# Reordering of Vector-engine work: the feature-map step inside the attention chunk routine, and the order of the routing-weight steps

A Trainium2 kernel in raw Bass, reviewed for correctness before it was run.

## The reference

~~~python
import numpy as np
import jax
import jax.numpy as jnp
def _softmax(x, axis=-1):
    return jax.nn.softmax(x, axis=axis)
def _gelu(x):
    return jax.nn.gelu(x, approximate=True)
def _silu(x):
    return jax.nn.silu(x)
def _sigmoid(x):
    return jax.nn.sigmoid(x)
def _layernorm(x, axis=-1, eps=1e-05):
    m = jnp.mean(x, axis=axis, keepdims=True)
    v = jnp.var(x, axis=axis, keepdims=True)
    return (x - m) / jnp.sqrt(v + eps)
def _scatter_add(tgt, idx, src, axis=0):
    return tgt.at[idx].add(src)
def _segment_sum(src, seg, n):
    return jax.ops.segment_sum(src, seg, n)
kernel_name = 'mk_seq_postln_d1_jaxref_r8_343fdb'
def setup_inputs(seed: int=0):
    np.random.seed(seed)
    _w = jnp.asarray
    def _L0_attn_setup():
        import jax, jax.numpy as jnp
        import numpy as np
        NUM_HEADS = 16
        HIDDEN = 128
        HEAD_DIM = HIDDEN // NUM_HEADS
        B, L = (2, 256)
        key = jax.random.key(seed)
        ks = jax.random.split(key, 5)
        scale = 1.0 / np.sqrt(HIDDEN)
        return {'x': jax.random.normal(ks[0], (B, L, HIDDEN), dtype=jnp.float32), 'Wq': jax.random.normal(ks[1], (HIDDEN, HIDDEN), dtype=jnp.float32) * scale, 'Wk': jax.random.normal(ks[2], (HIDDEN, HIDDEN), dtype=jnp.float32) * scale, 'Wv': jax.random.normal(ks[3], (HIDDEN, HIDDEN), dtype=jnp.float32) * scale, 'Wo': jax.random.normal(ks[4], (HIDDEN, HIDDEN), dtype=jnp.float32) * scale}
    _L0_attn_in = _L0_attn_setup()
    def _L0_ffn_setup():
        import jax, jax.numpy as jnp
        import numpy as np
        B, L, D = (2, 128, 128)
        HID, E, K = (256, 8, 2)
        key = jax.random.key(seed)
        ks = jax.random.split(key, 4)
        std = 0.02
        return {'x': jax.random.normal(ks[0], (B, L, D), dtype=jnp.float32), 'router_scale': jnp.ones((D,), dtype=jnp.float32), 'router_w': jax.random.normal(ks[1], (D, E), dtype=jnp.float32) * std, 'gating_w': jax.random.normal(ks[2], (E, 2, HID, D), dtype=jnp.float32) * std, 'linear_w': jax.random.normal(ks[3], (E, HID, D), dtype=jnp.float32) * std, 'per_expert_scale': jnp.ones((E,), dtype=jnp.float32)}
    _L0_ffn_in = _L0_ffn_setup()
    _d = {'L0_attn_x': _L0_attn_in['x'], 'L0_attn_Wq': _L0_attn_in['Wq'], 'L0_attn_Wk': _L0_attn_in['Wk'], 'L0_attn_Wv': _L0_attn_in['Wv'], 'L0_attn_Wo': _L0_attn_in['Wo'], 'L0_ffn_router_scale': _L0_ffn_in['router_scale'], 'L0_ffn_router_w': _L0_ffn_in['router_w'], 'L0_ffn_gating_w': _L0_ffn_in['gating_w'], 'L0_ffn_linear_w': _L0_ffn_in['linear_w'], 'L0_ffn_per_expert_scale': _L0_ffn_in['per_expert_scale']}
    _x0 = _d['L0_attn_x']
    _d['L0_attn_x'] = jax.random.normal(jax.random.fold_in(jax.random.key(seed), 1), (1, 2048, 128), dtype=_x0.dtype)
    del _x0
    return _d
def reference(L0_attn_x, L0_attn_Wq, L0_attn_Wk, L0_attn_Wv, L0_attn_Wo, L0_ffn_router_scale, L0_ffn_router_w, L0_ffn_gating_w, L0_ffn_linear_w, L0_ffn_per_expert_scale):
    def _L0_attn_ref(x, Wq, Wk, Wv, Wo):
        import jax, jax.numpy as jnp
        import numpy as np
        NUM_HEADS = 16
        HIDDEN = 128
        HEAD_DIM = HIDDEN // NUM_HEADS
        B, L = (2, 256)
        b, l, _ = x.shape
        q = (x @ Wq.T).reshape(b, l, NUM_HEADS, HEAD_DIM)
        k = (x @ Wk.T).reshape(b, l, NUM_HEADS, HEAD_DIM)
        v = (x @ Wv.T).reshape(b, l, NUM_HEADS, HEAD_DIM)
        q = jax.nn.elu(q) + 1.0
        k = jax.nn.elu(k) + 1.0
        kv = jnp.einsum('blhd,blhe->blhde', k, v)
        kv_cumsum = jnp.cumsum(kv, axis=1)
        k_cumsum = jnp.cumsum(k, axis=1)
        out = jnp.einsum('blhd,blhde->blhe', q, kv_cumsum)
        normalizer = jnp.clip(jnp.einsum('blhd,blhd->blh', q, k_cumsum), 1e-06, None)
        out = out / normalizer[..., None]
        out = out.reshape(b, l, HIDDEN)
        return out @ Wo.T
    def _L0_ffn_ref(x, router_scale, router_w, gating_w, linear_w, per_expert_scale):
        import jax, jax.numpy as jnp
        import numpy as np
        B, L, D = (2, 128, 128)
        HID, E, K = (256, 8, 2)
        d = x.shape[-1]
        var = jnp.mean(jnp.square(x), axis=-1, keepdims=True)
        r_in = x * jax.lax.rsqrt(var + 1e-06)
        r_in = r_in * jax.lax.rsqrt(jnp.array(d, dtype=r_in.dtype)) * router_scale
        logits = jnp.dot(r_in, router_w).astype(jnp.float32)
        probs = jax.nn.softmax(logits, axis=-1)
        _, top_k_idx = jax.lax.top_k(logits, K)
        indicator = jax.nn.one_hot(top_k_idx, probs.shape[-1], dtype=probs.dtype)
        gate_weights = indicator.sum(axis=-2) * probs
        renorm = jnp.sum(gate_weights, axis=-1, keepdims=True)
        renorm = jnp.where(renorm > 0.0, renorm, 1.0)
        weights = probs / renorm
        top_k_w = jnp.take_along_axis(weights, top_k_idx, axis=-1)
        combine = jnp.einsum('blke,blk->ble', indicator, top_k_w)
        combine = combine * per_expert_scale
        gate0 = jnp.einsum('bld,ehd->bleh', x, gating_w[:, 0])
        gate1 = jnp.einsum('bld,ehd->bleh', x, gating_w[:, 1])
        act = jax.nn.gelu(gate0) * gate1
        out = jnp.einsum('bleh,ehd,ble->bld', act, linear_w, combine)
        return out.astype(x.dtype)
    x = L0_attn_x
    x = _layernorm(x + _L0_attn_ref(x, L0_attn_Wq, L0_attn_Wk, L0_attn_Wv, L0_attn_Wo), axis=-1)
    x = _layernorm(x + _L0_ffn_ref(x, L0_ffn_router_scale, L0_ffn_router_w, L0_ffn_gating_w, L0_ffn_linear_w, L0_ffn_per_expert_scale), axis=-1)
    return x
_drawn_inputs = setup_inputs
def setup_inputs(seed=0):
    import zlib
    import numpy as np
    out = dict(_drawn_inputs(seed))
    spreads = {'L0_ffn_router_scale': (1.0, 0.6), 'L0_ffn_per_expert_scale': (1.0, 0.6)}
    factors = {'L0_attn_Wq': 3.459,
     'L0_ffn_router_w': 8.0,
     'L0_ffn_gating_w': 8.0,
     'L0_ffn_linear_w': 8.0}
    for name, (base, spread) in spreads.items():
        noise = np.random.default_rng([zlib.crc32(name.encode()), seed]).standard_normal(out[name].shape)
        drawn = base * np.exp(spread * noise) if base else spread * noise
        out[name] = jnp.asarray(drawn.astype(out[name].dtype))
    for name, factor in factors.items():
        out[name] = (out[name] * factor).astype(out[name].dtype)
    return out
~~~

## The kernel before

This version passed the check below.

Parts that the change does not touch are left out, as marked.

~~~python
from contextlib import ExitStack
import concourse.bass as bass
from concourse import mybir
from concourse.alu_op_type import AluOpType as ALU
F32 = mybir.dt.float32
F32R = mybir.dt.float32r
BF16 = mybir.dt.bfloat16
I32 = mybir.dt.int32
U32 = mybir.dt.uint32
ACT = mybir.ActivationFunctionType
AX = mybir.AxisListType
P = 128
D = 128
T = 2048
CHUNKS = T // P
GROUP = 4
GROUPS = CHUNKS // GROUP
PAIR = 2
PAIRS = CHUNKS // PAIR
PE_PAIRS = (3, 5, 6, 7)
POOL_PAIRS = (1, 2, 4)
V_PAIR = PAIRS - 1
H, HD = 16, 8
HE = HD + 1
KV = H * HE * HD
HEADS = [(0, 6), (6, 12), (12, 16)]
E, K, HID = 8, 2, 256
HB = HID // P
REGION = T + P
SPARE = E * REGION
BUFS = 8
FULL = T * K // P
TILES = FULL + E - 1
ROUNDS, REST = divmod(TILES, BUFS)
NSPARE = TILES - FULL
PADS = E + NSPARE
ROW = D + 2
LN_EPS, RMS_EPS, DEN_MIN = 1e-5, 1e-6, 1e-6
BELOW = -3.0e38
CONST = {}
# ... lines 41 to 45 left out
NCONST = _at
class Steps:
    def __init__(self, eng, sem):
        self.eng, self.sem, self.base, self.n = eng, sem, 0, 0
    def start(self, base):
        self.base, self.n = base, 0
    def ready(self, last=0):
        self.eng.wait_ge(self.sem, self.base + self.n - last)
    def did(self, ins):
        ins.then_inc(self.sem, 1)
# ... lines 56 to 59 left out
def build(nc, xT, x, wqkv, wo, rw, rscale, pes, gate_w, lin_w, consts, out):
    zbuf = nc.dram_tensor("zbuf", (SPARE + NSPARE * P, ROW), F32, kind="Internal").ap()
    both = nc.dram_tensor("both", (K * T + PADS * P, D), F32, kind="Internal").ap()
    with ExitStack() as ctx:
        def sb(name, shape, dt=F32):
            return ctx.enter_context(nc.sbuf_tensor(name, shape, dt))
        def bank(name, shape):
            return ctx.enter_context(nc.psum_tensor(name, shape, F32))
        def sem(name):
            return ctx.enter_context(nc.semaphore(name))
        C = sb("C", [P, NCONST])
# ... lines 71 to 77 left out
        w_r = sb("w_r", [P, E])
        pes_b = sb("pes_b", [P, E])
        w_g = sb("w_g", [P, E, 2 * HID])
        w_l = sb("w_l", [P, E * HB * D])
# ... lines 82 to 113 left out
        R = {n: sb("r_" + n, [P, GROUP, E]) for n in ("eq1", "key1", "rest", "eq2", "key2")}
        R1 = {n: sb("r_" + n, [P, GROUP]) for n in ("m1", "k1", "m2", "k2", "gap", "dlog", "elog", "esum")}
        ind = sb("ind", [P, GROUP * E], BF16)
        stri_b = sb("stri_b", [P, P], BF16)
        ones_b = sb("ones_b", [P, P], BF16)
        ind12 = sb("ind12", [P, K, GROUP, E])
        R["ind1"], R["ind2"] = ind12[:, 0], ind12[:, 1]
        pe12 = sb("pe12", [P, K, GROUP, E])
        pe_of = sb("pe_of", [P, K, GROUP])
        w12 = sb("w12", [P, K, GROUP])
        base = sb("base", [P, E])
        pos12 = sb("pos12", [P, K, GROUP, E])
# ... lines 126 to 157 left out
        B = [bank(f"bank{i}", [P, 512]) for i in range(8)]
# ... lines 159 to 208 left out
        dlog_done = sem("dlog_done")
        elog_done = sem("elog_done")
        ind_done = sem("ind_done")
        rank_done = sem("rank_done")
        rank_used = sem("rank_used")
# ... lines 214 to 253 left out
        def total_of(g):
            c = slice(PAIR * g, PAIR * g + PAIR)
            return sum_ps[g].rearrange("p (c d) -> p c d", d=D) if g in PE_PAIRS else s2[:, c, :]
        def exists(g, m):
            return not isinstance(g, int) or 0 <= GROUP * g + m < CHUNKS
        def groups(eng, step, start=lambda g: None):
            for m in range(-2, 2):
                step(0, m, None)
            for m in range(2, 6):
                step(0, m, None)
            for g in range(1, GROUPS - 1):
                start(g)
# ... lines 266 to 289 left out
        def _(sp):
# ... lines 291 to 296 left out
            sp.dma_start(w_rs[:, :], rscale).then_inc(rs_loaded, 16)
            sp.dma_start(pes_b[:, :], pes).then_inc(wr_loaded, 16)
            sp.dma_start(xs[:, :, :], x.rearrange("(c p) d -> p c d", p=P)).then_inc(x_loaded, 16)
            def load(g):
# ... lines 301 to 359 left out
        def _(pool):
# ... lines 361 to 367 left out
            def outer(g, m):
                n, s = GROUP * g + m, m % GROUP
                pool.wait_ge(phi_done, n + 1)
                after(pool, pre_done, 3 * (n - GROUP + 1))
                a = v1[:, s, :].rearrange("p (h e) -> p h e", e=HE).unsqueeze(3).to_broadcast([P, H, HE, HD])
                b = qk[:, s, D:2 * D].rearrange("p (h d) -> p h d", d=HD).unsqueeze(2).to_broadcast([P, H, HE, HD])
                pool.tensor_tensor(kv[:, s, :].rearrange("p (h e d) -> p h e d", e=HE, d=HD), a, b,
                                   ALU.mult).then_inc(kv_done, 1)
            def roots(g):
                pool.wait_ge(vare_done, g + 1)
                pool.tensor_tensor(root[:, g], vare[:, g],
                                   const("half").rearrange("p (k c) -> p k c", k=2), ALU.pow).then_inc(root_done, 1)
            def scatter(g, part=range(GROUP)):
                pool.wait_ge(route_done, g + 1)
                for j in part:
                    for r in range(K):
                        pool.indirect_dma_start(
                            zbuf, bass.IndirectOffsetOnAxis(ap=slot[:, g, r, j:j + 1].bitcast(U32), axis=0),
                            rows[:, GROUP * g + j, r, :], None).then_inc(scattered, 16)
            def step(g, m, route):
                if route == 0:
                    if g >= 2:
                        scatter(g - 2, (0,))
                    roots(g - 1)
                if exists(g, m + 2):
                    outer(g, m + 2)
                if route == 0 and g >= 2:
# ... lines 395 to 397 left out
            for m in range(-2, 2):
                step(0, m, None)
            for g in range(GROUPS):
                for m in range(2, 6):
                    step(g, m, m - 2 if g else None)
            last = GROUPS - 1
            roots(last)
            scatter(last - 1)
            scatter(last)
            def place(k, b):
                pool.wait_ge(yout_done, k + 1)
                pool.sem_inc(scatter_go, 1)
                pool.indirect_dma_start(
                    both, bass.IndirectOffsetOnAxis(ap=zin[:, b, D + 1:D + 2].bitcast(U32), axis=0),
                    yout[:, b, :], None).then_inc(placed[b], 16)
            with pool.Fori(0, ROUNDS) as i:
                for b in range(BUFS):
# ... lines 415 to 417 left out
            def power(g):
                c = slice(PAIR * g, PAIR * g + PAIR)
                pool.wait_ge(fvar_done, g + 1)
                pool.tensor_tensor(frs[:, c], fvar[:, c], const("half")[:, 0:PAIR], ALU.pow).then_inc(frs_done, 1)
            def add(g):
                c = slice(PAIR * g, PAIR * g + PAIR)
                pool.wait_ge(pl_loaded[g], 16)
                pool.tensor_tensor(s1[:, c, :], pl[:, c, 0, :], pl[:, c, 1, :], ALU.add).then_inc(s1_done, 1)
            for g in range(PAIRS + 2):
                if g in POOL_PAIRS:
                    add(g)
                if g >= 2:
                    power(g - 2)
        @block.tensor
        def _(pe):
# ... lines 433 to 458 left out
            def turn_o(g, m):
                n = GROUP * g + m
                pe.wait_ge(o_done, n + 1)
                pe.wait_ge(qT_done, n + 2 if exists(g, m + 1) else CHUNKS)
                pe.transpose(oT_ps, o[:, m % 2, :], const("ident")).then_inc(oTp_done, 1)
            def put_out(g, m):
# ... lines 465 to 496 left out
            def ranks(g):
                pe.wait_ge(ind_done, g + 1)
                if g:
                    pe.wait_ge(rank_used, g)
                pe.matmul(rank_ps, const("ones")[0:1, :],
                          base[0:1, :].unsqueeze(1).to_broadcast([1, GROUP + 1, E]), start=True, stop=False)
                n = GROUP * E
                pe.matmul(rank_ps[:, 0:n], stri_b[:, :], ind[:, :], start=False, stop=False)
# ... lines 505 to 514 left out
            def step(g, m, route):
                if route == 2:
                    if exists(g, m - 1):
                        prefix(g, m - 1)
                    if exists(g, m + 2):
                        project(g, m + 2)
                    pe.wait_ge(qT_done, GROUP * g + m if exists(g, m - 1) else CHUNKS)
                    turn_z(g - 1)
                    if exists(g, m - 1):
                        state(g, m - 1)
                    pe.wait_ge(y_used, GROUP * g + m - 2 if exists(g, m - 3) else CHUNKS)
                    logits(g - 1)
                    if exists(g, m - 2):
                        turn_o(g, m - 2)
                        pe.wait_ge(lgs_done, g)
                        put_out(g, m - 2)
                    return
                first = isinstance(g, int) and g == 0 and m == 1
                if exists(g, m + 2) and not first:
                    project(g, m + 2)
                if isinstance(g, int) and g == 0 and m == -1:
                    clear_state()
                if exists(g, m - 1):
                    prefix(g, m - 1)
                if first:
                    project(g, m + 2)
                if exists(g, m - 2):
                    turn_o(g, m - 2)
                if route == 3 and exists(g, m - 1):
                    pe.wait_ge(o_done, GROUP * g + m - 1)
                    ranks(g - 1)
                    pe.wait_ge(rank_used, g)
                if exists(g, m - 1):
                    state(g, m - 1)
                if exists(g, m - 2):
                    if isinstance(g, int) and g == 0 and m == 2:
                        pe.wait_ge(set_up, 5)
                        pe.wait_ge(wr_loaded, 32)
                        pe.wait_ge(x_loaded, 16)
                    put_out(g, m - 2)
                if route == 3 and not exists(g, m - 1):
                    ranks(g - 1)
            groups(pe, step)
            last = GROUPS - 1
            turn_last_z()
            last_logits()
            ranks(last)
            expert = [pe.alloc_register(f"expert{b}") for b in range(4)]
            def look_up(k, b):
# ... lines 564 to 610 left out
        def _(ac):
# ... lines 612 to 644 left out
            def normalise(g, chunks=range(GROUP)):
                ac.wait_ge(shift_done, g + 1)
                ac.wait_ge(root_done, g + 1)
                for i in chunks:
                    c = GROUP * g + i
                    ac.activation(rows[:, c, :, 0:D],
                                  y[:, c % (2 * GROUP), :].unsqueeze(1).to_broadcast([P, K, D]), ACT.Identity,
                                  bias=shift[:, c:c + 1], scale=root[:, g, 0, i:i + 1]).then_inc(z_done, 1)
            def copy_zT(g):
# ... lines 654 to 658 left out
                    ac.wait_ge(zTp_done, GROUPS + half)
                    ac.copy(zT[:, chunks, :].rearrange("p c t -> p (c t)"),
                            turned[:, chunks.start * P:chunks.stop * P]).then_inc(zT_done, 1)
            def copy_logits(g):
                ac.wait_ge(lg_done, g + 1)
                ac.copy(lgs[:, :, :].rearrange("p c e -> p (c e)"), lg_ps).then_inc(lgs_done, 1)
            def exp_logits(g):
                ac.wait_ge(dlog_done, g + 1)
                ac.activation(R1["elog"][:, :], R1["dlog"][:, :], ACT.Exp).then_inc(elog_done, 1)
            def split_weights(i):
                ac.wait_ge(wg_loaded[i], 16)
                for e in range(i * E // GROUP, (i + 1) * E // GROUP):
                    ac.copy(w_hi[:, e, :], w_g[:, e, :]).then_inc(w_hi_done, 1)
            ac.preload_act_table_set("exp_and_others")
            ac.wait_ge(pool_set_up, 1)
            def step(g, m, route):
                if route == 1:
                    if exists(g, m - 1):
                        copy_qT(g, m - 1)
                    if exists(g, m - 2):
                        copy_oT(g, m - 2)
                    normalise(g - 1)
                    if exists(g, m + 2):
                        inputs(g, m + 2)
                elif route == 2:
                    if exists(g, m - 1):
                        copy_qT(g, m - 1)
                    copy_zT(g - 1)
                    if exists(g, m + 2):
                        inputs(g, m + 2)
                    copy_logits(g - 1)
                    if exists(g, m - 2):
                        copy_oT(g, m - 2)
                else:
                    if exists(g, m + 2):
                        inputs(g, m + 2)
                    if exists(g, m - 1):
                        copy_qT(g, m - 1)
                    if exists(g, m - 2):
                        copy_oT(g, m - 2)
                if route == 0:
                    spread(g - 1)
                if route == 3 and is_last(g):
                    spread(g, (2,))
                if exists(g, m - 2):
                    copy_y(g, m - 2)
                if route == 2:
                    exp_logits(g - 1)
                    if is_last(g):
                        spread(g, (0, 1))
                if route == 3:
                    if is_last(g):
                        spread(g, (3,))
                if isinstance(g, int) and g == 0 and m >= 2:
                    split_weights(m - 2)
            groups(ac, step)
            last = GROUPS - 1
            ahead = range(GROUP // 2)
            normalise(last, ahead)
            copy_last_zT()
            copy_logits(last)
            exp_logits(last)
            ac.preload_act_table_set("gelu_apprx_tanh_and_others")
            def split_zin(k, b, rnd):
                ac.wait_ge(zinTp_done, k + 1)
                ac.copy(zin_hi[:, b % 2, :], zinT_ps[b % 2][:, 0:P]).then_inc(zin_hi_done, 1)
            def gelu_gate(k, b, rnd):
                ac.wait_ge(gate_done, k + 1)
                ac.activation(gelu[:, b % 2, :], gate_ps[b % 2][:, 0:HID], ACT.Gelu_apprx_tanh).then_inc(gelu_done, 1)
            def copy_actT(k, b, rnd):
                ac.wait_ge(actTp_done, k + 1)
                ac.copy(actT[:, b % 2, :, :].rearrange("p h t -> p (h t)"), actT_ps[b % 2][:, 0:HID])\
                  .then_inc(actT_done, 1)
            tiles(ac, (0, split_zin), (1, gelu_gate), (2, copy_actT))
            for g in range(V_PAIR):
                ac.wait_ge(fshift_done, g + 1)
                ac.wait_ge(frs_done, g + 1)
                for j in range(PAIR):
                    i = PAIR * g + j
                    ac.activation(res[:, i, :], total_of(g)[:, j, :], ACT.Identity, bias=fshift[:, i:i + 1],
                                  scale=frs[:, i:i + 1]).then_inc(res_done, 1)
        @block.vector
        def _(ve):
            st = Steps(ve, dve_steps)
            ve.memset(zero[:, :], 0.0).then_inc(set_up, 1)
            ve.wait_ge(c_loaded, 16)
            ve.tensor_copy(stri_b[:, :], const("stri")).then_inc(set_up, 1)
            ve.tensor_copy(ones_b[:, :], const("ones")).then_inc(set_up, 1)
            ve.tensor_copy(rows[:, :, :, D + 1].bitcast(I32),
                           const("tok").rearrange("p (c r) -> p c r", r=K)).then_inc(set_up, 1)
            ve.wait_ge(wr_loaded, 32)
            ve.wait_ge(scattered, 16)
            ve.wait_ge(rs_loaded, 16)
            ve.tensor_scalar(w_r[:, :], w_r0[:, :], w_rs[:, 0:1], None, ALU.mult).then_inc(set_up, 1)
            st.chain(ve.tensor_copy(base[:, :], const("ebase")))
            def heads(t, n=H):
                return t.rearrange("p (h e) -> p h e", e=HE)
            def features(g, m):
                n, s = GROUP * g + m, m % GROUP
                ve.wait_ge(act_in, 3 * (n + 1))
                after(ve, state_done, n - GROUP + 1)
                after(ve, kv_done, n - GROUP + 1)
                ve.scalar_tensor_tensor(out=qk[:, s, :], in0=eqk[:, m % 2, :], scalar=1.0, in1=rqk[:, m % 2, :],
                                        op0=ALU.min, op1=ALU.add).then_inc(phi_done, 1)
            def mask_state(g, m):
                n = GROUP * g + m
                if isinstance(g, int) and n < 1:
                    ve.wait_ge(state_zero, 1)
                else:
                    ve.wait_ge(state_done, n)
                after(ve, inter_done, n - 1)
                ve.tensor_tensor(state_m[:, m % 2, :], state_ps, const("block"), ALU.mult).then_inc(state_used, 1)
            def attend(g, m, between):
                n, s = GROUP * g + m, m % GROUP
                q = qk[:, s, 0:D].rearrange("p (h d) -> p h d", d=HD)
                for b, (h0, h1) in enumerate(HEADS):
                    ve.wait_ge(pre_done, 3 * n + b + 1)
                    if b == 0:
                        after(ve, summed, n)
                    nh = h1 - h0
                    cols = nh * HE * HD
                    ve.tensor_tensor(
                        prod[:, h0 * HE * HD:h1 * HE * HD].rearrange("p (h e d) -> p h e d", e=HE, d=HD),
                        pre_ps[b][:, 0:cols].rearrange("p (h e d) -> p h e d", e=HE, d=HD),
                        q[:, h0:h1, :].unsqueeze(2).to_broadcast([P, nh, HE, HD]), ALU.mult).then_inc(pre_used, 1)
                    between(b)
                ve.wait_ge(pre_used, 3 * (n + 1))
                after(ve, inter_used, n)
                ve.tensor_reduce(num[:, :], prod[:, :].rearrange("p (c d) -> p c d", d=HD), AX.X,
                                 ALU.add).then_inc(summed, 1)
                between(3)
                if exists(g, m + 1):
                    mask_state(g, m + 1)
                between(4)
                ve.wait_ge(inter_done, n + 1)
                ve.wait_ge(summed, n + 1)
                after(ve, o_done, n)
                ve.tensor_tensor(inter_ps, inter_ps, num[:, :], ALU.add).then_inc(inter_used, 1)
                if exists(g, m + 3):
                    features(g, m + 3)
                between(5)
                ve.wait_ge(inter_used, n + 1)
                ve.tensor_scalar(den[:, :], heads(inter_ps)[:, :, HD], DEN_MIN, None, ALU.max).then_inc(den_done, 1)
                between(6)
                ve.wait_ge(den_done, n + 1)
                ve.reciprocal(rden[:, :], den[:, :]).then_inc(rden_done, 1)
                between(7)
                ve.wait_ge(rden_done, n + 1)
                after(ve, oTp_done, n - 1)
                ve.tensor_tensor(o[:, m % 2, :].rearrange("p (h d) -> p h d", d=HD), heads(inter_ps)[:, :, 0:HD],
                                 rden[:, :].unsqueeze(2).to_broadcast([P, H, HD]), ALU.mult).then_inc(o_done, 1)
                between(8)
            def by_token(t):
                return t.unsqueeze(2).to_broadcast([P, GROUP, E])
            def by_rank(t):
                return t.unsqueeze(1).to_broadcast([P, K, GROUP, E])
            def tt(out, a, b, op, last=0):
                st.ready(last)
                st.did(ve.tensor_tensor(out, a, b, op))
            def ts(out, a, s1, s2, op0, op1=None, last=0):
                st.ready(last)
                st.did(ve.tensor_scalar(out, a, s1, s2, op0) if op1 is None else
                       ve.tensor_scalar(out, a, s1, s2, op0, op1))
            def reduce(out, a, op, last=0):
                st.ready(last)
                st.did(ve.tensor_reduce(out, a, AX.X, op))
            def inverse(out, a, last=0):
                st.ready(last)
                st.did(ve.reciprocal(out, a))
            def copy(out, a, last=0):
                st.ready(last)
                st.did(ve.tensor_copy(out, a))
            desc = const("desc").rearrange("p (c e) -> p c e", e=E)
            A = {n: t[:, :, :] for n, t in R.items()} | {n: t[:, :] for n, t in R1.items()}
            def cols(g):
                return slice(GROUP * g, GROUP * g + GROUP)
            def mean(g, a, b):
                ve.wait_ge(y_used, GROUP * g + b)
                c = slice(GROUP * g + a, GROUP * g + b)
                ve.tensor_scalar(negm[:, c], ysum[:, c], -1.0 / D, None, ALU.mult).then_inc(negm_done, 1)
            def mean_and_variance(g, i):
                if i == 1:
                    mean(g, 0, GROUP)
                if i == 4:
                    ve.wait_ge(ssq_done, GROUP * g + GROUP)
                    ts(vare[:, g, 0], ssq[:, cols(g)], 1.0 / D, LN_EPS, ALU.mult, ALU.add)
                if i == 5:
                    inverse(vrec[:, :], vare[:, g, 0])
                if i == 6:
                    tt(vrel[:, :], ssq[:, cols(g)], vrec[:, :], ALU.mult)
                if i == 7:
                    st.ready()
                    ve.tensor_scalar(vare[:, g, 1], vrel[:, :], D * RMS_EPS, None, ALU.add)\
                      .then_inc(vare_done, 1)
            def shifts_of(g):
                ve.wait_ge(root_done, g + 1)
                ve.wait_ge(negm_done, g + 2 if is_last(g) else g + 1)
                ve.tensor_tensor(shift[:, cols(g)], negm[:, cols(g)], root[:, g, 0], ALU.mult)\
                  .then_inc(shift_done, 1)
            def choose(g, i):
                logit = lgs[:, :, :]
                if i == 3:
                    ve.wait_ge(lgs_done, g + 1)
                    reduce(A["m1"], logit, ALU.max)
                if i == 4:
                    tt(A["eq1"], logit, by_token(A["m1"]), ALU.is_equal)
                    tt(A["key1"], A["eq1"], desc, ALU.mult)
                if i == 5:
                    reduce(A["k1"], A["key1"], ALU.max)
                    tt(A["ind1"], desc, by_token(A["k1"]), ALU.is_equal)
                if i == 6:
                    st.ready()
                    st.did(ve.scalar_tensor_tensor(out=A["rest"], in0=A["ind1"], scalar=BELOW, in1=logit,
                                                   op0=ALU.mult, op1=ALU.add))
                    reduce(A["m2"], A["rest"], ALU.max)
                if i == 7:
                    tt(A["eq2"], A["rest"], by_token(A["m2"]), ALU.is_equal)
                    tt(A["key2"], A["eq2"], desc, ALU.mult)
                if i == 8:
                    reduce(A["k2"], A["key2"], ALU.max)
                    tt(A["ind2"], desc, by_token(A["k2"]), ALU.is_equal)
                    tt(A["gap"], A["m2"], A["m1"], ALU.subtract, last=1)
                    st.ready(1)
                    ve.tensor_tensor(ind[:, :].rearrange("p (c e) -> p c e", e=E), A["ind1"], A["ind2"],
                                     ALU.add).then_inc(ind_done, 1)
                    st.ready()
                    ve.tensor_tensor(A["dlog"], A["gap"], root[:, g, 1], ALU.mult).then_inc(dlog_done, 1)
            def weigh_and_place(g, i):
                if i == 0:
                    tt(pe12[:, :, :, :], pes_b[:, :].unsqueeze(1).unsqueeze(1).to_broadcast([P, K, GROUP, E]),
                       ind12[:, :, :, :], ALU.mult)
                if i == 1:
                    reduce(pe_of[:, :, :], pe12[:, :, :, :], ALU.add)
                if i == 2:
                    ve.wait_ge(rank_done, g + 1)
                    tt(pos12[:, :, :, :],
                       by_rank(rank_ps[:, 0:GROUP * E].rearrange("p (c e) -> p c e", e=E)), ind12[:, :, :, :],
                       ALU.mult, last=1)
                    st.ready()
                    ve.tensor_copy(base[:, :], rank_ps[:, GROUP * E:]).then_inc(rank_used, 1)
                if i == 3:
                    ve.wait_ge(elog_done, g + 1)
                    ts(A["esum"], A["elog"], 1.0, None, ALU.add)
                if i == 4:
                    inverse(w12[:, 0], A["esum"])
                if i == 5:
                    tt(w12[:, 1], w12[:, 0], A["elog"], ALU.mult)
                if i == 6:
                    tt(rows[:, cols(g), :, D].rearrange("p c r -> p r c"), w12[:, :, :], pe_of[:, :, :], ALU.mult)
                if i == 7:
                    st.ready()
                    ve.tensor_reduce(slot[:, g], pos12[:, :, :, :], AX.X, ALU.max).then_inc(route_done, 1)
            behind = range(GROUP // 2, GROUP)
            def normalise_behind():
                g = GROUPS - 1
                ve.wait_ge(shift_done, GROUPS)
                for i in behind:
                    c = GROUP * g + i
                    ve.tensor_scalar(rows[:, c, :, 0:D],
                                     y[:, c % (2 * GROUP), :].unsqueeze(1).to_broadcast([P, K, D]),
                                     root[:, g, 0, i:i + 1], shift[:, c:c + 1], ALU.mult, ALU.add)\
                      .then_inc(v_z_done, 1)
            def centre(g, i):
                if i == 0:
                    shifts_of(g)
            parts = (mean_and_variance, centre, choose, weigh_and_place)
            def step(g, m, route):
                def between(i):
                    if route == 2 and i == 5 and is_last(g):
                        mean(g, 0, GROUP - 1)
                    if route is not None:
                        parts[route](g - 1, i)
                if exists(g, m - 1):
                    attend(g, m - 1, between)
                else:
                    if exists(g, m + 2):
                        features(g, m + 2)
                    if isinstance(g, int) and g == 0 and m == 0:
                        mask_state(0, 0)
                    for i in range(9):
                        if route == 3 and i == 2:
                            mean(g, GROUP - 1, GROUP)
                        if route == 3 and i == 5:
                            mean_and_variance(g, 4)
                        if route == 3 and i == 6:
                            mean_and_variance(g, 5)
                            mean_and_variance(g, 6)
                            mean_and_variance(g, 7)
                        if route == 3 and i == 8:
                            shifts_of(g)
                            normalise_behind()
                        between(i)
            groups(ve, step)
            last = GROUPS - 1
            for part in parts[2:]:
                for i in range(9):
                    part(last, i)
            ve.wait_ge(rank_used, GROUPS)
            ve.tensor_copy(cnt_i[:, :], base[:, :]).then_inc(cnt_done, 1)
            st.chain(ve.scalar_tensor_tensor(out=nt_f[:, :], in0=base[:, :], scalar=float(P - 1),
                                             in1=const("ebase"), op0=ALU.add, op1=ALU.subtract))
            st.chain(ve.tensor_copy(nt_i[:, :], nt_f[:, :]))
            st.chain(ve.tensor_scalar(nt_s[:, :], nt_i[:, :], P.bit_length() - 1, None, ALU.arith_shift_right))
            st.chain(ve.tensor_copy(ntile[:, :], nt_s[:, :]))
            cum = ntile
            for by, nxt in ((1, cumA), (2, cumB), (4, cumC)):
                st.did(ve.tensor_copy(nxt[:, 0:by], cum[:, 0:by]))
                st.chain(ve.tensor_tensor(nxt[:, by:E], cum[:, by:E], cum[:, 0:E - by], ALU.add))
                cum = nxt
            st.chain(ve.tensor_scalar(skip[:, :], ntile[:, :], float(-P), float(REGION), ALU.mult, ALU.add))
            a, b = CONST["tile"]
            num_t = C[0:1, a:b]
            tt(past[:, :, :], cum[0:1, :].unsqueeze(1).to_broadcast([1, TILES, E]),
               num_t.unsqueeze(2).to_broadcast([1, TILES, E]), ALU.is_le)
            st.ready()
            tt(pskip[:, :, :], past[:, :, :], skip[0:1, :].unsqueeze(1).to_broadcast([1, TILES, E]), ALU.mult)
            st.ready()
            st.chain(ve.tensor_reduce(te_f[:, :], past[:, :, :], AX.X, ALU.add))
            st.chain(ve.tensor_reduce(tr_f[:, :], pskip[:, :, :], AX.X, ALU.add))
            st.chain(ve.tensor_scalar(te_g[:, :], te_f[:, :], float(E - 1), None, ALU.min))
            st.chain(ve.tensor_copy(tile_e[:, :], te_g[:, :]))
            st.chain(ve.scalar_tensor_tensor(out=tr_g[:, :], in0=num_t, scalar=float(P), in1=tr_f[:, :],
                                             op0=ALU.mult, op1=ALU.add))
            ve.tensor_copy(tile_r[:, :], tr_g[:, :]).then_inc(table_done, 1)
            ve.wait_ge(table_done, 1)
            ve.wait_ge(w_hi_done, E)
            for e in range(E):
                ve.tensor_tensor(w_lo[:, e, :], w_g[:, e, :], w_hi[:, e, :].bitcast(F32),
                                 ALU.subtract).then_inc(w_lo_done, 1)
            def rest_zin(k, b, rnd):
                ve.wait_ge(zin_hi_done, k + 1)
                ve.tensor_tensor(zin_lo[:, b % 2, :], zinT_ps[b % 2][:, 0:P], zin_hi[:, b % 2, :].bitcast(F32),
                                 ALU.subtract).then_inc(zin_lo_done, 1)
            def activate(k, b, rnd):
                ve.wait_ge(gelu_done, k + 1)
                ve.scalar_tensor_tensor(out=act[:, b % 2, :], in0=gelu[:, b % 2, :], scalar=zin[:, b, D:D + 1],
                                        in1=gate_ps[b % 2][:, HID:2 * HID], op0=ALU.mult, op1=ALU.mult)\
                  .then_inc(act_done, 1)
            def take(k, b, rnd):
                ve.wait_ge(yp_done, k + 1)
                ve.tensor_copy(yout[:, b, :], yout_ps[b % 2][:, 0:D]).then_inc(yout_done, 1)
            tiles(ve, (0, rest_zin), (3, take), (1, activate))
            ve.wait_ge(v_z_done, GROUP // 2)
            ve.wait_ge(z_done, CHUNKS - GROUP // 2)
            def total(g):
                c = slice(PAIR * g, PAIR * g + PAIR)
                if g in POOL_PAIRS:
                    ve.wait_ge(s1_done, POOL_PAIRS.index(g) + 1)
                else:
                    ve.wait_ge(pl_loaded[g], 16)
                    ve.tensor_tensor(s1[:, c, :], pl[:, c, 0, :], pl[:, c, 1, :], ALU.add).then_inc(s1v_done, 1)
                    ve.wait_ge(s1v_done, sum(h not in PE_PAIRS + POOL_PAIRS for h in range(g + 1)))
                ve.tensor_tensor(s2[:, c, :], s1[:, c, :], z_of(c), ALU.add).then_inc(s2_done, 1)
            def statistics(g):
                if g in PE_PAIRS:
                    ve.wait_ge(sum_done, PE_PAIRS.index(g) + 1)
                else:
                    ve.wait_ge(s2_done, sum(h not in PE_PAIRS for h in range(g + 1)))
                for j in range(PAIR):
                    ve.bn_stats(fstat[:, PAIR * g + j, :], total_of(g)[:, j, :]).then_inc(fstat_done, 1)
            def aggregate(g):
                ve.wait_ge(fstat_done, PAIR * (g + 1))
                for i in range(PAIR * g, PAIR * g + PAIR):
                    ve.bn_aggr(fmv[:, i, :], fstat[:, i, :]).then_inc(fmv_done, 1)
            def variances(g):
                c = slice(PAIR * g, PAIR * g + PAIR)
                ve.wait_ge(fmv_done, PAIR * (g + 1))
                ve.tensor_scalar(fvar[:, c], fmv[:, c, 1], LN_EPS, None, ALU.add).then_inc(fvar_done, 1)
            def shifts(g):
                c = slice(PAIR * g, PAIR * g + PAIR)
                ve.wait_ge(frs_done, g + 1)
                ve.scalar_tensor_tensor(out=fshift[:, c], in0=fmv[:, c, 0], scalar=-1.0, in1=frs[:, c],
                                        op0=ALU.mult, op1=ALU.mult).then_inc(fshift_done, 1)
            for g in range(PAIRS + 2):
                if g < PAIRS and g not in PE_PAIRS:
# ... lines 1034 to 1043 left out
            for j in range(PAIR):
                i = PAIR * V_PAIR + j
                ve.tensor_scalar(res[:, i, :], total_of(V_PAIR)[:, j, :], frs[:, i:i + 1], fshift[:, i:i + 1],
                                 ALU.mult, ALU.add).then_inc(res_v_done, 1)
def constants():
    import numpy as np
    c = np.zeros((P, NCONST), np.float32)
    i = np.arange(P)
    def put(name, v):
        a, b = CONST[name]
        c[:, a:b] = v
    put("tri", i[:, None] <= i[None, :])
    put("stri", i[:, None] < i[None, :])
    put("ident", np.eye(P))
    put("ones", 1.0)
    put("block", (i[:, None] // HD) == (np.arange(H * HE)[None, :] // HE))
    put("desc", np.tile(E - np.arange(E), GROUP)[None, :])
    put("tok", K * i[:, None] + (K * P * np.arange(CHUNKS)[:, None] + np.arange(K)[None, :]).reshape(1, -1))
    put("ebase", (np.arange(E) * REGION)[None, :])
    put("tile", np.arange(TILES)[None, :])
    put("half", -0.5)
    put("pad", K * T + i[:, None] + P * np.arange(PADS)[None, :])
    return c
def kernel(**inputs):
# ... lines 1068 to 1087 left out
    args = [nc.dram_tensor("in_" + k, v.shape, F32, kind="ExternalInput").ap() for k, v in arrays.items()]
    out = nc.dram_tensor("out_0", (T, D), F32, kind="ExternalOutput").ap()
# ... lines 1090 to 1093 left out
~~~

## The change

The change issues the feature map for chunk n+3 at the start of a chunk's attention work on the Vector engine instead of in the middle. The GPSIMD outer product and the later TensorE steps can then start sooner. It also reorders `weigh_and_place` so that the exponential's sum and reciprocal come first and the per-expert scale product comes later. Independent instructions fill the gaps there, and two waits are relaxed with `last=1`.

~~~diff
--- before.py
+++ after.py
@@ -770,8 +770,10 @@
                 ve.tensor_tensor(state_m[:, m % 2, :], state_ps, const("block"), ALU.mult).then_inc(state_used, 1)
             def attend(g, m, between):
                 n, s = GROUP * g + m, m % GROUP
                 q = qk[:, s, 0:D].rearrange("p (h d) -> p h d", d=HD)
+                if exists(g, m + 3):
+                    features(g, m + 3)
                 for b, (h0, h1) in enumerate(HEADS):
                     ve.wait_ge(pre_done, 3 * n + b + 1)
                     if b == 0:
                         after(ve, summed, n)
@@ -793,10 +795,8 @@
                 ve.wait_ge(inter_done, n + 1)
                 ve.wait_ge(summed, n + 1)
                 after(ve, o_done, n)
                 ve.tensor_tensor(inter_ps, inter_ps, num[:, :], ALU.add).then_inc(inter_used, 1)
-                if exists(g, m + 3):
-                    features(g, m + 3)
                 between(5)
                 ve.wait_ge(inter_used, n + 1)
                 ve.tensor_scalar(den[:, :], heads(inter_ps)[:, :, HD], DEN_MIN, None, ALU.max).then_inc(den_done, 1)
                 between(6)
@@ -884,26 +884,26 @@
                     st.ready()
                     ve.tensor_tensor(A["dlog"], A["gap"], root[:, g, 1], ALU.mult).then_inc(dlog_done, 1)
             def weigh_and_place(g, i):
                 if i == 0:
-                    tt(pe12[:, :, :, :], pes_b[:, :].unsqueeze(1).unsqueeze(1).to_broadcast([P, K, GROUP, E]),
-                       ind12[:, :, :, :], ALU.mult)
+                    ve.wait_ge(elog_done, g + 1)
+                    ts(A["esum"], A["elog"], 1.0, None, ALU.add)
                 if i == 1:
-                    reduce(pe_of[:, :, :], pe12[:, :, :, :], ALU.add)
+                    inverse(w12[:, 0], A["esum"])
                 if i == 2:
                     ve.wait_ge(rank_done, g + 1)
+                    ve.wait_ge(ind_done, g + 1)
                     tt(pos12[:, :, :, :],
                        by_rank(rank_ps[:, 0:GROUP * E].rearrange("p (c e) -> p c e", e=E)), ind12[:, :, :, :],
                        ALU.mult, last=1)
                     st.ready()
                     ve.tensor_copy(base[:, :], rank_ps[:, GROUP * E:]).then_inc(rank_used, 1)
                 if i == 3:
-                    ve.wait_ge(elog_done, g + 1)
-                    ts(A["esum"], A["elog"], 1.0, None, ALU.add)
+                    tt(pe12[:, :, :, :], pes_b[:, :].unsqueeze(1).unsqueeze(1).to_broadcast([P, K, GROUP, E]),
+                       ind12[:, :, :, :], ALU.mult)
                 if i == 4:
-                    inverse(w12[:, 0], A["esum"])
-                if i == 5:
-                    tt(w12[:, 1], w12[:, 0], A["elog"], ALU.mult)
+                    tt(w12[:, 1], w12[:, 0], A["elog"], ALU.mult, last=1)
+                    reduce(pe_of[:, :, :], pe12[:, :, :, :], ALU.add, last=1)
                 if i == 6:
                     tt(rows[:, cols(g), :, D].rearrange("p c r -> p r c"), w12[:, :, :], pe_of[:, :, :], ALU.mult)
                 if i == 7:
                     st.ready()
~~~

## The check

The check is the build for the chip, then a run in the instruction-level simulator with its race detector on. The run must end, and the outputs must be finite and agree with the reference within bounds. The ways it can end:

A. it passes
B. a data race: two accesses to the same memory (SBUF, PSUM or DRAM) that nothing orders, a PSUM bank conflict among them
C. a semaphore race: a wait that different increments can meet, or an increment or clear that is not ordered with a wait and can change what the wait sees
D. deadlock or hang: instructions wait on each other for ever, whether the build finds the cycle, the simulator stops, or the run times out
E. NaN or inf turns up in an output or on the way
F. wrong values: finite, but they differ from the reference by more than the check allows
G. a read of memory that was never written or still holds another tile's data, or an access out of bounds
H. the build refuses the kernel: no space, an operand or instruction that the hardware rules do not allow, or a check of the builder such as low-precision accumulation
I. the chip stops the program with an error

## The review, before the run

**Moved `features`, its buffers.** `features(g, m + 3)` in attend(n) writes `qk[:, (m+3) % 4]`, the slot of chunk n-1.
- The Vector reads of that slot belong to attend(n-1), which already passed `ve.wait_ge(pre_used, 3 * (n + 1))` for its own n.
- The GPSIMD and TensorE readers are covered by `after(ve, kv_done, n - GROUP + 1)` and `after(ve, state_done, n - GROUP + 1)`, which come to n for chunk n+3.
- `mask_state` in attend(n-1) already waited for `state_done` n.

There is no new race on `qk`.

**Moved `features`, its progress.** The call waits `ve.wait_ge(act_in, 3 * (n + 1))`, so Vector now stops at the top of attend(n) until ScalarE has run `inputs` for chunk n+3. Both belong to the same step index: Vector's `step(g, m)` runs `attend(g, m - 1)`, which calls `features(g, m + 2)`. ScalarE's `step(g, m)` runs `inputs(g, m + 2)`. Whatever ScalarE does before `inputs` must therefore not need anything from this attend.

- Routes 0, 3 and None: `inputs` comes first in the ScalarE step. TensorE's `project(g, m + 2)` is also early; at g=0, m=1 it follows `prefix(0, 0)`, which should not need attend(0). No cycle is visible.
- Route 2: `copy_qT`, then `copy_zT(g - 1)`, then `inputs`. `copy_zT` needs `turn_z`, fed by `normalise` one step earlier. No visible dependence on the current attend.
- Route 1: `copy_qT`, `copy_oT`, `normalise(g - 1)`, then `inputs(g, m + 2)`. `normalise` begins with `ac.wait_ge(shift_done, g + 1)`. For these groups `shift_done` comes from `shifts_of`, called by `centre(g, i)` at i == 0. That is `between(0)` of the same attend, after the first head block's multiply.

**Numbers for the first routed group, g=1.** Taking route = m - 2, as the GPSIMD loop passes it, route 1 is m=3.
- Vector enters attend(1, 2), chunk 6, and first calls `features(1, 5)`, chunk 9, which needs `act_in` >= 30.
- ScalarE has finished `inputs` through chunk 8, so `act_in` is 27.
- ScalarE's next blocking call is `normalise(0)`, which needs `shift_done` >= 1. The value is 0.
- The only instruction that raises it is `shifts_of(0)`, in `between(0)`, behind Vector's blocked `act_in` wait.

Each engine runs its own stream in order, so neither wait can be met. In the old code `features` came after `between(4)`. `shifts_of` had then already issued, and ScalarE could pass `normalise` and reach `inputs`. `exists(1, 5)` is true because 9 < 16, so the call is not skipped. `groups` is partly omitted, but both engines use it, so they share the step index. Any m at which route 1 falls in g=1 still has an existing m+2.

**`weigh_and_place`.**
- `esum` is followed by the reciprocal with a full `st.ready()`.
- `pos12` with `last=1` skips only the reciprocal, which it does not read. The added `ind_done` wait is on a count already issued by `choose`.
- The `base` copy still waits for everything.
- `w12[:, 1]` with `last=1` skips only `pe12`; `w12[:, 0]` is complete.
- The `pe_of` reduction with `last=1` skips only `w12[:, 1]`; `pe12` is counted.
- The product at i=6 waits for all of them.
- Waiting for `elog_done` at i=0 is safe, since `exp_logits(g - 1)` is in ScalarE's previous step. In the tail it follows `copy_logits(last)`.

**Shapes, dtypes, numerics.** The operands and arithmetic are unchanged; only the order moves. Nothing new is read uninitialised, and no new operand form appears for the builder.

**Least trust:** the first `features` call in `attend` at route 1, against `normalise(g - 1)` ahead of `inputs(g, m + 2)` on ScalarE.

Chances: A 3%, B 2%, C 1%, D 91%, E 0.5%, F 1%, G 0.5%, H 0.5%, I 0.5%.

Forecast: D

## The result

The version deadlocked.

~~~text
DeadlockException: Deadlock detected!
simulate(): machine quiescent with 17 timeline(s) still parked — deadlock:
  core 0 I-1992: parked on SemWait { wait: SyncWait { sync_type: semaphore, id: 140, ant_name: Some("shift_done"), wait_mode: sem_ge_imm, wait_value: Some(1), wait_reg: None }, receive_overhead_ns: 4 }
  core 0 I-2546: parked on SemWait { wait: SyncWait { sync_type: semaphore, id: 117, ant_name: Some("act_in"), wait_mode: sem_ge_imm, wait_value: Some(30), wait_reg: None }, receive_overhead_ns: 11 }
  core 0 I-484: parked on SemWait { wait: SyncWait { sync_type: semaphore, id: 118, ant_name: Some("phi_done"), wait_mode: sem_ge_imm, wait_value: Some(10), wait_reg: None }, receive_overhead_ns: 8 }
  core 0 I-88: parked on SemWait { wait: SyncWait { sync_type: semaphore, id: 116, ant_name: Some("qkv_done"), wait_mode: sem_ge_imm, wait_value: Some(11), wait_reg: None }, receive_overhead_ns: 0 }
  core 0 I-919: parked on DeviceAcquire { device: Engine { engine: PE, component: WAIT_STAGE }, role: OTHER, parts: DeviceParts { mask: 65535, mode: 0 } }
  core 0 I-919: parked on SemWait { wait: SyncWait { sync_type: semaphore, id: 123, ant_name: Some("pre_used"), wait_mode: sem_ge_imm, wait_value: Some(19), wait_reg: None }, receive_overhead_ns: 29 }
  core 0 I-921: parked on DeviceAcquire { device: Engine { engine: PE, component: WAIT_STAGE }, role: OTHER, parts: DeviceParts { mask: 65535, mode: 0 } }
  core 0 I-923: parked on DeviceAcquire { device: Engine { engine: PE, component: WAIT_STAGE }, role: OTHER, parts: DeviceParts { mask: 65535, mode: 0 } }
  core 0 I-925: parked on DeviceAcquire { device: Engine { engine: PE, component: WAIT_STAGE }, role: OTHER, parts: DeviceParts { mask: 65535, mode: 0 } }
  Core 0: DVE waits for ACT, ACT waits for DVE.
  The program has branches, so an instruction said to be still to come may never run.
  Core 0: DVE is stuck at I-2546 (EventSemaphore, just before kernel.py:761): act_in (Sem117) is 27 and must be >= 30. ACT I-1999 (Activation, kernel.py:616) would add 1, but comes 6 instructions after I-1992, where ACT is stuck; 20 more instructions would add to it.
  Core 0: ACT is stuck at I-1992 (EventSemaphore, just before kernel.py:650): shift_done (Sem140) is 0 and must be >= 1. DVE I-2553 (TensorTensor, kernel.py:856) would add 1, but comes 5 instructions after I-2546, where DVE is stuck; 3 more instructions would add to it.
[cut]
~~~

## The repair

A later version passed the same check. Against the failing version:

~~~diff
--- before.py
+++ after.py
@@ -671,21 +671,21 @@
                     ac.copy(w_hi[:, e, :], w_g[:, e, :]).then_inc(w_hi_done, 1)
             ac.preload_act_table_set("exp_and_others")
             ac.wait_ge(pool_set_up, 1)
             def step(g, m, route):
                 if route == 1:
                     if exists(g, m - 1):
                         copy_qT(g, m - 1)
                     if exists(g, m - 2):
                         copy_oT(g, m - 2)
-                    normalise(g - 1)
                     if exists(g, m + 2):
                         inputs(g, m + 2)
+                    normalise(g - 1)
                 elif route == 2:
                     if exists(g, m - 1):
                         copy_qT(g, m - 1)
                     copy_zT(g - 1)
                     if exists(g, m + 2):
                         inputs(g, m + 2)
                     copy_logits(g - 1)
                     if exists(g, m - 2):
                         copy_oT(g, m - 2)
@@ -913,19 +913,19 @@
                 g = GROUPS - 1
                 ve.wait_ge(shift_done, GROUPS)
                 for i in behind:
                     c = GROUP * g + i
                     ve.tensor_scalar(rows[:, c, :, 0:D],
                                      y[:, c % (2 * GROUP), :].unsqueeze(1).to_broadcast([P, K, D]),
                                      root[:, g, 0, i:i + 1], shift[:, c:c + 1], ALU.mult, ALU.add)\
                       .then_inc(v_z_done, 1)
             def centre(g, i):
-                if i == 0:
+                if i == 1:
                     shifts_of(g)
             parts = (mean_and_variance, centre, choose, weigh_and_place)
             def step(g, m, route):
                 def between(i):
                     if route == 2 and i == 5 and is_last(g):
                         mean(g, 0, GROUP - 1)
                     if route is not None:
                         parts[route](g - 1, i)
                 if exists(g, m - 1):
~~~

## Which parts matter

Each of these was run through the same check:

- only the part of the repair at lines 680 to 683 (from `normalise(g - 1)`) of the failing version: passed the check
- only the part of the repair at lines 922 to 922 (from `if i == 0:`) of the failing version: deadlocked, as before

## Why

**The lines.** The change moves `features(g, m + 3)` from behind the `inter_ps` addition to the top of `attend`, ahead of the `HEADS` loop. `features` begins with `ve.wait_ge(act_in, 3 * (n + 1))`, so Vector now waits for ScalarE before it does any other work in that call of `attend`. On ScalarE, route 1 of `step` runs `normalise(g - 1)` before `inputs(g, m + 2)`. `normalise` begins with `ac.wait_ge(shift_done, g + 1)`.

**The numbers.** The tool has DVE waiting for `act_in` to reach 30 while it stands at 27. By the formula, 30 is 3 × (9 + 1), so this is `features` for chunk 9, called from `attend` for chunk 6, which is g = 1 and m = 2. The value 27 is three increments for each of chunks 0 to 8. ACT waits for `shift_done` to reach 1, which is `normalise(0)`.

**Vector, in code order.** The waiter is I-2546, the `act_in` wait at the top of `attend(1, 2)`. After it come the first head block's multiply and then `between(0)`. There `centre` at `i == 0` calls `shifts_of(0)`, whose `tensor_tensor` raises `shift_done`. The tool places that instruction, I-2553, five instructions after I-2546.

**ScalarE, in code order.** The waiter is I-1992, the `shift_done` wait in `normalise(0)`. After it comes `inputs(1, 5)`, which feeds chunk 9. The tool places the next increment of `act_in`, I-1999, six instructions after I-1992.

So each engine's wait stands in front of the instruction that the other engine needs. Neither stream can move, and two of the other parked waits follow from that:
- I-484 waits for `phi_done` 10, which chunk 9's `features` would give.
- I-919 waits for `pre_used` 19, which is 3 × 6 + 1, the first head block's multiply of chunk 6.

In the version before, `features` stood after `between(4)`. `shifts_of(0)` had therefore already been issued when Vector came to wait for `act_in`, and the same ScalarE order was harmless.

**The repair.** Moving `normalise(g - 1)` below `inputs(g, m + 2)` in ScalarE's route 1 removes the fault, and it passed alone. ScalarE now runs `inputs` for chunk 9 without first needing `shift_done`. `act_in` reaches 30, Vector goes on to `between(0)`, and `shift_done` then releases `normalise(0)`. This breaks the cycle, so it is a cure and does not merely silence the check.

Changing `if i == 0:` to `if i == 1:` in `centre` does not help. Alone it deadlocked as before, since `between(1)` also lies behind the `act_in` wait.

The reordered `weigh_and_place` has no part in the fault. The repaired version keeps it and passes.

**Not settled.** The code counts to the same cycle for g = 2 (`attend` of chunk 10 and `features` of chunk 13), but the run stopped at the first one. For g = 3 chunk 17 does not exist, so `exists` skips the call. The runs do not show what the move from `i == 0` to `i == 1` is worth. Keeping ScalarE's order and putting `features` back after `between(4)`, with the rest of the change kept, was not run.

## On a chip

A chip would hang as well: the Trainium skill's architecture overview says that each engine runs its own instruction stream and that engines synchronise only through semaphores, and neither semaphore here can reach its count. The skill's page on debugging hangs lists an unsatisfiable set of semaphore waits as a cause of a hang. No run on a chip is shown.

## The review in hindsight

The review was right in both the letter and the place. The deciding step was to set ScalarE's and Vector's order side by side for the same step index and to note that `shift_done` "comes from `shifts_of`, called by `centre(g, i)` at i == 0", behind the moved wait. Its values (30 needed, 27 present, `shift_done` at 0 and 1 needed) are those the tool printed.

One link was taken over rather than read: that route 1 falls at m = 3 comes from the GPSIMD loop, because `groups` is partly omitted. The review said so, and the tool's 30 confirms chunk 9.

For routes 0, 3 and None it closed on "No cycle is visible" and "should not need attend(0)", which is weaker than a counted order. The repaired version passes with those routes unchanged.

## What to carry to other kernels

When a step that waits on another engine is moved earlier in one engine's stream, list every signal that the stream now issues only after that wait. Then read the other engine's stream up to the instruction that satisfies the wait, and check that it waits for none of those signals, directly or through a third engine. Do this for every variant of the step, since here only the route with `normalise` ahead of `inputs` closed the cycle. The cure here was to place the instruction that feeds the early wait ahead of the wait on the late signal; moving the late signal later still, as the second part of the repair did alone, leaves the cycle in place.
